# A change to a kernel

A Trainium2 kernel in raw Bass. Each change is traced through the code before it is run; then its result is given, and at the end why.

## The inputs

The reference program's inputs, by name, type and shape:

~~~text
dense_ctx: float32 [2048, 16]
ids: int32 [2048, 27]
tbl_0: float32 [1000, 128]
tbl_1: float32 [12500, 128]
tbl_2: float32 [125000, 128]
tbl_3: float32 [1250, 128]
tbl_4: float32 [1000, 128]
tbl_5: float32 [1250, 128]
tbl_6: float32 [1000, 128]
tbl_7: float32 [1250, 128]
tbl_8: float32 [1250, 128]
tbl_9: float32 [12500, 128]
tbl_10: float32 [12500, 128]
tbl_11: float32 [12500, 128]
tbl_12: float32 [1000, 128]
tbl_13: float32 [12500, 128]
tbl_14: float32 [1250, 128]
tbl_15: float32 [12500, 128]
tbl_16: float32 [12500, 128]
tbl_17: float32 [1000, 128]
tbl_18: float32 [1000, 128]
tbl_19: float32 [1250, 128]
tbl_20: float32 [12500, 128]
tbl_21: float32 [1250, 128]
tbl_22: float32 [1250, 128]
tbl_23: float32 [1250, 128]
tbl_24: float32 [1000, 128]
tbl_25: float32 [1250, 128]
tbl_26: float32 [1000, 128]
W_top1: float32 [367, 512]
b_top1: float32 [512]
W_top2: float32 [512, 256]
b_top2: float32 [256]
W_top3: float32 [256, 1]
~~~

## The kernel

This version passes the check below.

~~~python
import concourse.bass as bass
from concourse import mybir
F32 = mybir.dt.float32
F32R = mybir.dt.float32r
F16 = mybir.dt.float16
I32 = mybir.dt.int32
ALU = mybir.AluOpType
ACT = mybir.ActivationFunctionType
P = 128
QUAD = 32
NF = 27
D = 128
BATCH = 2048
TILES = BATCH // P
PAIRS = TILES // 2
CTX = 16
H1, H2 = 512, 256
C1, C2 = H1 // P, H2 // P
SG = 4
RG = 8
ROUNDS = P // (SG * RG)
HUBS = 3
X, Y, Z = HUBS, HUBS + (NF - HUBS) // 3, HUBS + 2 * (NF - HUBS) // 3
PLACES = NF + HUBS
NJ = NF - 1
PROWS = (SG - 1) * QUAD + PLACES
JS = 4
CTX_BLOCK = 4 * JS - 1
CTX_ROW = QUAD * (CTX_BLOCK // JS)
PACKING = [[(PLACES, 0, Z + 6, 4), (PLACES, 4, X + 4, 4), (PLACES, 8, Z, 4), (PLACES, 12, Z + 4, 3)],
           [(NF, 0, X, 4), (Z, 4, Y + 4, 3), (Z, 7, Z + 7, 1), (Y, 8, X, 4), (Y, 12, X + 4, 3)],
           [(Z, 0, Y, 4), (Y, 7, Y + 7, 1)]]
STEPS = len(PACKING)
PICKED = (17, 18, 26, 24, 0, 12)
NPICK = len(PICKED)
GATHERED = [f for f in range(NF) if f not in PICKED]
VOCAB = 1000
VP = 125
VC = VOCAB // VP
PARTS = 2
NHOT = 3
TG = 4
WITH_CTX = 3
SIZES = [TG, TG, TG, 1, TG, TG]
NTG = len(SIZES)
GROUPS = [GATHERED[sum(SIZES[:g]):sum(SIZES[:g + 1])] for g in range(NTG)]
assert sum(SIZES) == len(GATHERED) and SIZES[WITH_CTX] + 2 <= TG
FIRST_TILE = [("rows", 0), ("rows", 1), ("rows", 2), ("rows", 3), ("pick", 0), ("pick", 1),
              ("rows", 4), ("pick", 2), ("pick", 3), ("rows", 5), ("pick", 4), ("pick", 5)]
FIRST_OF_ALL = [("rows", 0), ("pick", 0), ("pick", 1), ("rows", 1), ("pick", 2), ("rows", 2),
                ("pick", 3), ("rows", 3), ("rows", 4), ("rows", 5), ("pick", 4), ("pick", 5)]
SECOND_TILE = [("rows", g) for g in range(NTG)]
BANKS = len(FIRST_TILE) + len(SECOND_TILE)
assert BANKS % 2 == 0
assert all(FIRST_OF_ALL.index(x) <= FIRST_TILE.index(x)
           for x in [("rows", NTG - 1)] + [("pick", k) for k in range(NPICK - NHOT, NPICK)])
def weight_runs():
    held = {}
    for n, block, column, count in [copied for step in PACKING for copied in step]:
        held.update({(p, block + k): (p % NF, (column + k) % NF) for p in range(n) for k in range(count)})
    where = {}
    for (p, block), (i, j) in sorted(held.items(), key=lambda x: x[1][0] > x[1][1]):
        if i != j:
            where.setdefault((min(i, j), max(i, j)), (p, block))
    assert len(where) == NF * (NF - 1) // 2
    left = {at: j * (j - 1) // 2 + i for (i, j), at in where.items()}
    out = []
    while left:
        found = []
        for (p, block), row in left.items():
            down = across = 1
            while left.get((p + down, block)) == row + down:
                down += 1
            while (block + across) % JS and left.get((p, block + across)) == row + across:
                across += 1
            found += [(row, down, p, block, False), (row, across, p, block, True)]
        row, count, p, block, across = max(found, key=lambda x: x[1])
        for k in range(count):
            del left[(p, block + k) if across else (p + k, block)]
        out.append((row, count, p, block, across))
    return out
def runs(features):
    out = []
    for k, f in enumerate(features):
        if out and out[-1][1] + out[-1][2] == f:
            out[-1] = (out[-1][0], out[-1][1], out[-1][2] + 1)
        else:
            out.append((k, f, 1))
    return out
def emb_count(i, h, kind, k):
    first = FIRST_OF_ALL if isinstance(i, int) and i == 0 else FIRST_TILE
    n = len(first) + SECOND_TILE.index((kind, k)) if h else first.index((kind, k))
    return BANKS * i + n + 1
def build(nc, dense_ctx, ids, tables, W1, b1, W2, b2, W3, out):
    ids_tiles = ids.rearrange("(p t) f -> p t f", t=TILES)
    ctx_tiles = dense_ctx.rearrange("(p t) c -> p t c", t=TILES)
    ids_rows = nc.dram_tensor("ids_rows", (NPICK, BATCH), F16, kind="Internal").ap()
    from contextlib import ExitStack
    stack = ExitStack()
    with stack:
        def sb(name, shape, dt=F32):
            return stack.enter_context(nc.sbuf_tensor(name, shape, dt))
        def ps(name, shape):
            return stack.enter_context(nc.psum_tensor(name, shape, F32))
        def sem(name):
            return stack.enter_context(nc.semaphore(name))
        ids_sb = [sb(f"ids_{h}", [P, NF], I32) for h in range(2)]
        ctx_sb = sb("ctx_sb", [P, 2, CTX])
        rows = [sb(f"rows_{h}", [P, len(GATHERED), D]) for h in range(2)]
        embT = sb("embT", [P, 2 * P, QUAD])
        dots = sb("dots", [P, JS, 2 * P])
        w1_sb = sb("w1_sb", [P, JS, H1])
        w2_sb = sb("w2_sb", [P, C1, H2])
        w3_sb = sb("w3_sb", [P, C2])
        b1_sb = sb("b1_sb", [P, C1])
        b2_sb = sb("b2_sb", [P, C2])
        h1_sb = sb("h1_sb", [P, C1, 2 * P])
        h2_sb = sb("h2_sb", [P, C2, 2 * P])
        y_sb = sb("y_sb", [P, TILES])
        ident = sb("ident", [P, P])
        ids_all = sb("ids_all", [P, TILES, NF], I32)
        ids_f32 = sb("ids_f32", [P, NPICK, TILES])
        ids_f16 = sb("ids_f16", [NPICK * TILES, P], F16)
        ids_bc = sb("ids_bc", [P, NPICK, BATCH], F16)
        row_of_i32 = sb("row_of_i32", [P, VC], I32)
        row_of = sb("row_of", [P, VC])
        stage = [sb(f"stage_{n}", [P, VC * D]) for n in range(2)]
        late_rows = rows[1][:, :, :].rearrange("p f d -> p (f d)")
        table_f32 = [stage[0][:, :], stage[1][:, :], late_rows[:, 0:VC * D], late_rows[:, VC * D:2 * VC * D],
                     stage[0][:, :], stage[1][:, :]]
        parts = sb("parts", [P, NPICK, PARTS, VC * D], F32R)
        hot = sb("hot", [P, NHOT, VC, 2 * P], F32R)
        pE = [ps(f"pE_{n}", [P, TG, P]) for n in range(2)]
        pG = [ps(f"pG_{n}", [P, RG, P]) for n in range(2)]
        pM = [ps(f"pM_{n}", [P, 2, 2 * P]) for n in range(2)]
        pY = pM[0][:, 1, 0:2]
        pI = pM[0][:, 0, 0:P]
        w_loaded = sem("w_loaded")
        ids_all_loaded = sem("ids_all_loaded")
        ids_cast = sem("ids_cast")
        ids_turned = sem("ids_turned")
        ids_f16_made = sem("ids_f16_made")
        ids_rows_stored = sem("ids_rows_stored")
        ids_bc_loaded = [sem(f"ids_bc_loaded_{n}") for n in range(2)]
        row_of_steps = sem("row_of_steps")
        table_loaded = [sem(f"table_loaded_{k}") for k in range(NPICK)]
        part_s = sem("part_s")
        part_v = sem("part_v")
        w1_zeroed = sem("w1_zeroed")
        ident_steps = sem("ident_steps")
        zeroed = sem("zeroed")
        ids_loaded = [sem(f"ids_loaded_{h}") for h in range(2)]
        ctx_loaded = sem("ctx_loaded")
        arrived = [[sem(f"arrived_{h}_{g}") for g in range(NTG)] for h in range(2)]
        rows_free = sem("rows_free")
        tiles_begun = sem("tiles_begun")
        hot_made = sem("hot_made")
        emb_ready = sem("emb_ready")
        emb_copied = sem("emb_copied")
        multiplied = sem("multiplied")
        packed_v = sem("packed_v")
        packed_s = sem("packed_s")
        dots_v = sem("dots_v")
        dots_s = sem("dots_s")
        h1_summed = sem("h1_summed")
        h1_v, h1_s = sem("h1_v"), sem("h1_s")
        h2_summed = sem("h2_summed")
        h2_v, h2_s = sem("h2_v"), sem("h2_s")
        y_summed = sem("y_summed")
        y_copied = sem("y_copied")
        stored = sem("stored")
        w1_runs = weight_runs()
        W_DMAS = len(w1_runs) + 1 + 4
        block = stack.enter_context(nc.Block())
        @block.sync
        def _(sp):
            def load_ids(h, i):
                sp.dma_start(ids_sb[h][:, :], ids_tiles[:, 2 * i + h, :]).then_inc(ids_loaded[h], 16)
            def load_ctx(i):
                sp.dma_start(ctx_sb[:, :, :], ctx_tiles[:, bass.ds(2 * i, 2), :]).then_inc(ctx_loaded, 16)
            def load_table(k):
                sp.dma_start(table_f32[k][0:VP, :], tables[PICKED[k]].rearrange("(p c) d -> p (c d)", c=VC))\
                  .then_inc(table_loaded[k], 16)
            sp.dma_start(ids_all[:, :, :], ids_tiles).then_inc(ids_all_loaded, 16)
            load_ids(0, 0)
            for k in range(3):
                load_table(k)
            sp.wait_ge(ids_f16_made, 1)
            sp.dma_start(ids_rows.rearrange("f (t p) -> (f t) p", p=P), ids_f16[:, :]).then_inc(ids_rows_stored, 16)
            load_table(3)
            sp.wait_ge(ids_rows_stored, 16)
            for at, to in ((0, 2 * P), (2 * P, BATCH)):
                sp.dma_start(ids_bc[:, :, at:to], ids_rows[:, at:to].partition_broadcast(P))\
                  .then_inc(ids_bc_loaded[at > 0], 16)
            load_ids(1, 0)
            load_ctx(0)
            for k in range(4, NPICK):
                sp.wait_ge(part_v, k - 3)
                load_table(k)
            sp.wait_ge(w1_zeroed, 1)
            for row, count, place, b, across in w1_runs:
                p, s = QUAD * (b // JS) + place, b % JS
                to = w1_sb[p:p + 1, s:s + count, :] if across else w1_sb[p:p + count, s, :]
                rows_of_w1 = W1[row:row + count, :]
                sp.dma_start(to, rows_of_w1.unsqueeze(0) if across else rows_of_w1).then_inc(w_loaded, 16)
            sp.dma_start(w1_sb[CTX_ROW:CTX_ROW + CTX, CTX_BLOCK % JS, :], W1[NF * (NF - 1) // 2:, :])\
              .then_inc(w_loaded, 16)
            sp.dma_start(w2_sb[:, :, :], W2.rearrange("(c p) n -> p c n", p=P)).then_inc(w_loaded, 16)
            sp.dma_start(w3_sb[:, :], W3.rearrange("(c p) o -> p (c o)", p=P),
                         allow_slow_non_contiguous=True).then_inc(w_loaded, 16)
            sp.dma_start(b1_sb[:, :], b1.rearrange("(c p) -> p c", p=P),
                         allow_slow_non_contiguous=True).then_inc(w_loaded, 16)
            sp.dma_start(b2_sb[:, :], b2.rearrange("(c p) -> p c", p=P),
                         allow_slow_non_contiguous=True).then_inc(w_loaded, 16)
            with sp.Fori(1, PAIRS) as i:
                for h in range(2):
                    sp.wait_ge(emb_ready, emb_count(i - 1, h, "rows", NTG - 1))
                    load_ids(h, i)
                load_ctx(i)
            sp.wait_ge(y_copied, PAIRS + 2)
            sp.dma_start(out.rearrange("(p t) o -> p (t o)", t=TILES), y_sb[:, :]).then_inc(stored, 16)
            sp.wait_ge(stored, 16)
        @block.gpsimd
        def _(pool):
            def gather_pair(i, first):
                for h in range(2):
                    if not first:
                        pool.wait_ge(emb_ready, emb_count(i - 1, h, "rows", NTG - 1))
                        pool.sem_inc(rows_free, 1)
                    if first and h == 1:
                        pool.wait_ge(part_v, 4)
                    pool.wait_ge(ids_loaded[h], 16 * i + 16)
                    pool.sem_inc(tiles_begun, 1)
                    for g in range(NTG):
                        for f in GROUPS[g]:
                            pool.indirect_dma_start(
                                rows[h][:, GATHERED.index(f), :], None, tables[f],
                                bass.IndirectOffsetOnAxis(ids_sb[h][:, f:f + 1], 0),
                            ).then_inc(arrived[h][g], 16)
            pool.memset(ident[:, :], 0.0).then_inc(ident_steps, 1)
            pool.iota(row_of_i32[:, :], [[1, VC]], base=0, channel_multiplier=VC).then_inc(row_of_steps, 1)
            pool.wait_ge(ident_steps, 1)
            pool.affine_select(out=ident[:, :], in_=ident[:, :], compare_op=ALU.not_equal, fill=1.0,
                               base=0, pattern=[[-1, P]], channel_multiplier=1).then_inc(ident_steps, 1)
            gather_pair(0, True)
            with pool.Fori(1, PAIRS) as i:
                gather_pair(i, False)
        @block.tensor
        def _(pe):
            def bank_free(n, i, first):
                if n >= 2 or not first:
                    pe.wait_ge(emb_copied, BANKS * i + n - 1)
            def transpose_group(h, g, n, i, first=False):
                pe.wait_ge(arrived[h][g], 16 * len(GROUPS[g]) * (i + 1))
                bank_free(n, i, first)
                for k, f in enumerate(GROUPS[g]):
                    last = nc.tensor.transpose(pE[n % 2][:, k, :], rows[h][:, GATHERED.index(f), :], ident[:, :])
                if g == WITH_CTX and h == 1:
                    pe.wait_ge(ctx_loaded, 16 * i + 16)
                    for k in range(2):
                        last = nc.tensor.transpose(pE[n % 2][0:CTX, TG - 2 + k, :], ctx_sb[:, k, :], ident[:, :])
                last.then_inc(emb_ready, 1)
            def pick(k, n, i, first=False):
                if first:
                    pe.wait_ge(part_v, k + 1)
                pe.wait_ge(hot_made, NPICK * i + k + 1)
                bank_free(n, i, first)
                for c in range(VC):
                    for part in range(PARTS):
                        last = nc.tensor.matmul(
                            pE[n % 2][:, 0:2, :].rearrange("p a b -> p (a b)"), parts[0:VP, k, part, D * c:D * c + D],
                            hot[0:VP, k % NHOT, c, :], start=(c + part == 0), stop=(c == VC - 1 and part == PARTS - 1))
                last.then_inc(emb_ready, 1)
            def multiply_round(h, k, i, first=False):
                if k == 0:
                    pe.wait_ge(emb_copied, BANKS * i + (len(FIRST_TILE), BANKS)[h])
                if not (first and k < 2):
                    pe.wait_ge(dots_v, 2 * ROUNDS * i + ROUNDS * h + k - 1)
                    pe.wait_ge(dots_s, 2 * ROUNDS * i + ROUNDS * h + k - 1)
                for n in range(RG):
                    s = P * h + SG * (RG * k + n)
                    last = nc.tensor.matmul(
                        pG[k % 2][0:PROWS, n, 0:SG * NJ],
                        embT[:, s:s + SG, :].rearrange("p s f -> p (s f)")[:, 0:PROWS],
                        embT[:, s:s + SG, X:X + NJ], start=True, stop=True)
                last.then_inc(multiplied, 1)
            def layer1(n, rounds, at=0, size=2 * P):
                pe.wait_ge(dots_v, rounds)
                pe.wait_ge(dots_s, rounds)
                pe.wait_ge(y_copied, n + 1)
                for c in range(C1):
                    for s in range(JS):
                        last = nc.tensor.matmul(pM[c // 2][:, c % 2, 0:size], w1_sb[:, s, P * c:P * c + P],
                                                dots[:, s, at:at + size], start=(s == 0), stop=(s == JS - 1))
                    if c % 2:
                        last.then_inc(h1_summed, 1)
            def layer2(n, size=2 * P):
                pe.wait_ge(h1_s, 2 * n + 2)
                pe.wait_ge(h1_v, 2 * n + 2)
                for c in range(C2):
                    for k in range(C1):
                        last = nc.tensor.matmul(pM[c][:, 0, 0:size], w2_sb[:, k, P * c:P * c + P], h1_sb[:, k, 0:size],
                                                start=(k == 0), stop=(k == C1 - 1))
                    last.then_inc(h2_summed, 1)
            def layer3(n, size=2 * P):
                pe.wait_ge(h2_s, n + 1)
                pe.wait_ge(h2_v, n + 1)
                for h in range(size // P):
                    for k in range(C2):
                        last = nc.tensor.matmul(pY[:, h:h + 1], h2_sb[:, k, P * h:P * h + P],
                                                w3_sb[:, k:k + 1], start=(k == 0), stop=(k == C2 - 1))
                last.then_inc(y_summed, 1)
            def first_tile(i, first):
                for n, (kind, k) in enumerate(FIRST_OF_ALL if first else FIRST_TILE):
                    if kind == "rows":
                        transpose_group(0, k, n, i, first)
                        if not first and k < ROUNDS:
                            multiply_round(1, k, i - 1)
                    else:
                        pick(k, n, i, first)
            def second_tile(i, first, last):
                for g in range(NTG):
                    transpose_group(1, g, len(FIRST_TILE) + g, i, first)
                    if g == 0 and not first:
                        layer1(i - 1, 2 * ROUNDS * i)
                    if 1 <= g < ROUNDS:
                        multiply_round(0, g - 1, i, first)
                    if g == 2 and not first:
                        layer2(i - 1)
                    if g == 3 and not first:
                        layer3(i - 1)
                    if g == (WITH_CTX if last else NTG - 1):
                        multiply_round(0, ROUNDS - 1, i, first)
                    if g == 4 and last:
                        layer1(i, 2 * ROUNDS * i + ROUNDS, 0, P)
            pe.wait_ge(ident_steps, 2)
            pe.wait_ge(ids_cast, 1)
            nc.tensor.transpose(pI[0:NPICK * TILES, :], ids_f32[:, :, :].rearrange("p f t -> p (f t)"), ident[:, :])\
                .then_inc(ids_turned, 1)
            first_tile(0, True)
            pe.wait_ge(zeroed, 2)
            second_tile(0, True, False)
            pe.wait_ge(w_loaded, 16 * W_DMAS)
            with pe.Fori(1, PAIRS - 1) as i:
                first_tile(i, False)
                second_tile(i, False, False)
            first_tile(PAIRS - 1, False)
            second_tile(PAIRS - 1, False, True)
            layer2(PAIRS - 1, P)
            multiply_round(1, 0, PAIRS - 1)
            multiply_round(1, 1, PAIRS - 1)
            layer3(PAIRS - 1, P)
            multiply_round(1, 2, PAIRS - 1)
            multiply_round(1, 3, PAIRS - 1)
            layer1(PAIRS, 2 * ROUNDS * PAIRS, P, P)
            layer2(PAIRS, P)
            layer3(PAIRS, P)
        def copy_dots(eng, copy, h, k, i, quadrants, packed, done):
            before = (2 * ROUNDS * i + ROUNDS * h + k) * (STEPS - 1) * len(quadrants)
            for step in range(STEPS):
                for at, q in enumerate(quadrants):
                    if step:
                        eng.wait_ge(packed, before + (step - 1) * len(quadrants) + at + 1)
                    s0 = P * h + SG * RG * k + q
                    for n, b, column, count in PACKING[step]:
                        r, slot, c = QUAD * (b // JS), b % JS, NJ * q + column - X
                        last = copy(
                            dots[r:r + n, slot:slot + count, s0:s0 + SG * RG - SG + 1:SG].rearrange("p j n -> p n j"),
                            pG[k % 2][QUAD * q:QUAD * q + n, :, c:c + count])
                    if step < STEPS - 1:
                        last.then_inc(packed, 1)
            last.then_inc(done, 1)
        def copy_embeddings(copy, bank, h, kind, k):
            if kind == "pick":
                f = PICKED[k]
                for place in (f, NF + f) if f < HUBS else (f,):
                    last = copy(embT[:, :, place], bank[:, 0:2, :].rearrange("p a b -> p (a b)"))
            else:
                if h == 1 and k == WITH_CTX:
                    copy(dots[CTX_ROW:CTX_ROW + CTX, CTX_BLOCK % JS, :], bank[0:CTX, TG - 2:TG, :].rearrange("p a b -> p (a b)"))
                hubs = [f for f in GROUPS[k] if f < HUBS]
                for at, f, count in runs(GROUPS[k]) + [(at, NF + f, count) for at, f, count in runs(hubs)]:
                    last = copy(embT[:, P * h:P * h + P, f:f + count].rearrange("p s f -> p f s"),
                                bank[:, at:at + count, :])
            last.then_inc(emb_copied, 1)
        @block.vector
        def _(dve):
            def make_hot(k, i, first):
                if k >= NHOT:
                    dve.wait_ge(emb_ready, emb_count(i, 0, "pick", k - NHOT))
                elif not first:
                    dve.wait_ge(emb_ready, emb_count(i - 1, 0, "pick", k + NHOT * ((NPICK - 1 - k) // NHOT)))
                for c in range(VC):
                    last = nc.vector.tensor_scalar(hot[0:VP, k % NHOT, c, :], ids_bc[0:VP, k, bass.ds(2 * P * i, 2 * P)],
                                                   row_of[0:VP, c:c + 1], None, ALU.is_equal)
                last.then_inc(hot_made, 1)
            def copy_round(h, k, i):
                dve.wait_ge(multiplied, 2 * ROUNDS * i + ROUNDS * h + k + 1)
                copy_dots(dve, nc.vector.tensor_copy, h, k, i, (0, 1), packed_v, dots_v)
            def relu1(n, size=2 * P):
                dve.wait_ge(h1_summed, 2 * n + 2)
                for c in (2, 3):
                    nc.vector.tensor_scalar(h1_sb[:, c, 0:size], pM[1][:, c % 2, 0:size], b1_sb[:, c:c + 1], 0.0,
                                            ALU.add, ALU.max).then_inc(h1_v, 1)
            def relu2(n, size=2 * P):
                dve.wait_ge(h2_summed, C2 * n + 2)
                nc.vector.tensor_scalar(h2_sb[:, 1, 0:size], pM[1][:, 0, 0:size], b2_sb[:, 1:2], 0.0,
                                        ALU.add, ALU.max).then_inc(h2_v, 1)
            def copy_y(n, at, size=2):
                dve.wait_ge(y_summed, n + 1)
                nc.vector.tensor_copy(y_sb[:, bass.ds(at, size)], pY[:, 0:size]).then_inc(y_copied, 1)
            def first_tile(i):
                for r in range(ROUNDS):
                    copy_round(1, r, i - 1)
                for k in range(NHOT, NPICK):
                    make_hot(k, i, False)
            def second_tile(i, last):
                if not last:
                    make_hot(0, i + 1, False)
                relu1(i - 1)
                copy_round(0, 0, i)
                copy_round(0, 1, i)
                if not last:
                    make_hot(1, i + 1, False)
                relu2(i - 1)
                copy_round(0, 2, i)
                copy_y(i - 1, 2 * (i - 1))
                if not last:
                    make_hot(2, i + 1, False)
                copy_round(0, 3, i)
            def second_part(k):
                dve.wait_ge(part_s, k + 1)
                nc.vector.tensor_tensor(parts[0:VP, k, 1, :], table_f32[k][0:VP, :], parts[0:VP, k, 0, :],
                                        ALU.subtract).then_inc(part_v, 1)
            nc.vector.memset(w1_sb[:, :, :], 0.0).then_inc(w1_zeroed, 1)
            dve.wait_ge(ids_all_loaded, 16)
            for k, f in enumerate(PICKED):
                last = nc.vector.tensor_copy(ids_f32[:, k, :], ids_all[:, :, f])
            last.then_inc(ids_cast, 1)
            dve.wait_ge(row_of_steps, 1)
            nc.vector.tensor_copy(row_of[:, :], row_of_i32[:, :]).then_inc(row_of_steps, 1)
            for k in range(4):
                second_part(k)
            dve.wait_ge(row_of_steps, 2)
            dve.wait_ge(ids_bc_loaded[0], 16)
            make_hot(0, 0, True)
            make_hot(1, 0, True)
            second_part(4)
            second_part(5)
            make_hot(2, 0, True)
            nc.vector.memset(embT[:, :, PLACES:QUAD], 0.0).then_inc(zeroed, 1)
            make_hot(3, 0, True)
            nc.vector.memset(dots[:, :, :], 0.0).then_inc(zeroed, 1)
            for k in range(4, NPICK):
                make_hot(k, 0, True)
            nc.vector.memset(y_sb[:, :], 0.0).then_inc(y_copied, 1)
            dve.wait_ge(zeroed, 2)
            dve.wait_ge(ids_bc_loaded[1], 16)
            for r in range(ROUNDS):
                copy_round(0, r, 0)
                if r < NHOT:
                    make_hot(r, 1, False)
            dve.wait_ge(w_loaded, 16 * W_DMAS)
            with dve.Fori(1, PAIRS - 1) as i:
                first_tile(i)
                second_tile(i, False)
            first_tile(PAIRS - 1)
            second_tile(PAIRS - 1, True)
            relu1(PAIRS - 1, P)
            relu2(PAIRS - 1, P)
            copy_round(1, 0, PAIRS - 1)
            copy_round(1, 1, PAIRS - 1)
            copy_y(PAIRS - 1, TILES - 2, 1)
            copy_round(1, 2, PAIRS - 1)
            copy_round(1, 3, PAIRS - 1)
            relu1(PAIRS, P)
            relu2(PAIRS, P)
            copy_y(PAIRS, TILES - 1, 1)
        @block.scalar
        def _(act):
            def copy_bank(h, n, kind, k, i):
                act.wait_ge(emb_ready, BANKS * i + n + 1)
                copy_embeddings(nc.scalar.copy, pE[n % 2], h, kind, k)
            def copy_round(h, k, i):
                act.wait_ge(multiplied, 2 * ROUNDS * i + ROUNDS * h + k + 1)
                copy_dots(act, nc.scalar.copy, h, k, i, (2, 3), packed_s, dots_s)
            def relu1(n, size=2 * P):
                act.wait_ge(h1_summed, 2 * n + 1)
                for c in (0, 1):
                    nc.scalar.activation(h1_sb[:, c, 0:size], pM[0][:, c, 0:size], ACT.Relu, bias=b1_sb[:, c:c + 1])\
                        .then_inc(h1_s, 1)
            def relu2(n, size=2 * P):
                act.wait_ge(h2_summed, C2 * n + 1)
                nc.scalar.activation(h2_sb[:, 0, 0:size], pM[0][:, 0, 0:size], ACT.Relu, bias=b2_sb[:, 0:1])\
                    .then_inc(h2_s, 1)
            def first_tile(i, first):
                for n, (kind, k) in enumerate(FIRST_OF_ALL if first else FIRST_TILE):
                    copy_bank(0, n, kind, k, i)
                    if kind == "rows" and not first and k < ROUNDS:
                        copy_round(1, k, i - 1)
            def second_tile(i, first, last):
                for g in range(NTG):
                    copy_bank(1, len(FIRST_TILE) + g, "rows", g, i)
                    if g == 0 and not first:
                        relu1(i - 1)
                    if 1 <= g < ROUNDS:
                        copy_round(0, g - 1, i)
                    if g == 2 and not first:
                        relu2(i - 1)
                    if g == (WITH_CTX if last else NTG - 1):
                        copy_round(0, ROUNDS - 1, i)
                    if g == 4 and last:
                        relu1(i, P)
            act.wait_ge(ids_turned, 1)
            nc.scalar.copy(ids_f16[:, :], pI[0:NPICK * TILES, :]).then_inc(ids_f16_made, 1)
            for k in range(NPICK):
                act.wait_ge(table_loaded[k], 16)
                nc.scalar.copy(parts[0:VP, k, 0, :], table_f32[k][0:VP, :]).then_inc(part_s, 1)
            first_tile(0, True)
            act.wait_ge(zeroed, 2)
            second_tile(0, True, False)
            act.wait_ge(w_loaded, 16 * W_DMAS)
            with act.Fori(1, PAIRS - 1) as i:
                first_tile(i, False)
                second_tile(i, False, False)
            first_tile(PAIRS - 1, False)
            second_tile(PAIRS - 1, False, True)
            relu2(PAIRS - 1, P)
            for r in range(ROUNDS):
                copy_round(1, r, PAIRS - 1)
            relu1(PAIRS, P)
            relu2(PAIRS, P)
_TABLES = [f"tbl_{f}" for f in range(NF)]
_INS = ["dense_ctx", "ids", *_TABLES, "W_top1", "b_top1", "W_top2", "b_top2", "W_top3"]
def kernel(**inputs):
    import numpy as _np
    import concourse.bacc as _bacc
    from concourse import mybir as _mybir
    from concourse.bass_utils import run_bass_kernel_spmd as _run
    nc = _bacc.Bacc("TRN2", target_bir_lowering=False, num_devices=1)
    arrays, aps = {}, {}
    for name in _INS:
        a = _np.ascontiguousarray(inputs[name])
        arrays[f"in_{name}_dram"] = a
        aps[name] = nc.dram_tensor(f"in_{name}_dram", a.shape, _mybir.dt.from_np(a.dtype), kind="ExternalInput").ap()
    out = nc.dram_tensor("out_0_dram", (BATCH, 1), _mybir.dt.float32, kind="ExternalOutput").ap()
    build(nc, aps["dense_ctx"], aps["ids"], [aps[t] for t in _TABLES], aps["W_top1"], aps["b_top1"],
          aps["W_top2"], aps["b_top2"], aps["W_top3"], out)
    r = _run(nc, [arrays], core_ids=[0])
    return r.results[0]["out_0_dram"]
~~~

## The check

Each version is built for the chip and then run in the instruction-level simulator with its race detector on. The run must end, and the outputs must be finite and agree with the reference within bounds. A version can fail by a data race, a semaphore race, a deadlock, NaN or inf, wrong values, a read of memory that it has not written, or a refusal by the build. The simulator fills memory that was never written with NaN and refuses most reads of bytes that still belong to an earlier tile. The race detector takes semaphore waits and drains, with what follows from them, as order. Queue order serves between TensorE's matmuls and transposes, except in the row-tile case below; on another engine it does not order a compute instruction's write after an earlier compute instruction's read, whatever the distance. It also counts as data races, when nothing orders them, two engines on one PSUM bank and 32-partition quadrant, reads included; two matmuls from different row tiles of one tiling mode into one bank and quadrant; and two Pool instructions in which different Q7 cores both read or both write the same 16 partitions, the cores being counted from each operand's start partition. A wait on an engine's compute instruction covers its earlier compute instructions. Most reads of SBUF or PSUM bytes last written under another tensor's name are refused, padding included.

## Change 1, to the kernel above

~~~diff
--- before.py
+++ after.py
@@ -31,7 +31,7 @@
            [(NF, 0, X, 4), (Z, 4, Y + 4, 3), (Z, 7, Z + 7, 1), (Y, 8, X, 4), (Y, 12, X + 4, 3)],
            [(Z, 0, Y, 4), (Y, 7, Y + 7, 1)]]
 STEPS = len(PACKING)
-PICKED = (17, 18, 26, 24, 0, 12)
+PICKED = (17, 18, 26, 24, 0, 12, 6)
 NPICK = len(PICKED)
 GATHERED = [f for f in range(NF) if f not in PICKED]
 VOCAB = 1000
@@ -40,16 +40,14 @@
 PARTS = 2
 NHOT = 3
 TG = 4
-WITH_CTX = 3
-SIZES = [TG, TG, TG, 1, TG, TG]
-NTG = len(SIZES)
-GROUPS = [GATHERED[sum(SIZES[:g]):sum(SIZES[:g + 1])] for g in range(NTG)]
-assert sum(SIZES) == len(GATHERED) and SIZES[WITH_CTX] + 2 <= TG
-FIRST_TILE = [("rows", 0), ("rows", 1), ("rows", 2), ("rows", 3), ("pick", 0), ("pick", 1),
-              ("rows", 4), ("pick", 2), ("pick", 3), ("rows", 5), ("pick", 4), ("pick", 5)]
-FIRST_OF_ALL = [("rows", 0), ("pick", 0), ("pick", 1), ("rows", 1), ("pick", 2), ("rows", 2),
-                ("pick", 3), ("rows", 3), ("rows", 4), ("rows", 5), ("pick", 4), ("pick", 5)]
-SECOND_TILE = [("rows", g) for g in range(NTG)]
+NTG = len(GATHERED) // TG
+assert NTG * TG == len(GATHERED)
+GROUPS = [GATHERED[TG * g:TG * g + TG] for g in range(NTG)]
+FIRST_TILE = [("rows", 0), ("rows", 1), ("pick", 0), ("rows", 2), ("pick", 1), ("rows", 3), ("pick", 2),
+              ("pick", 3), ("rows", 4), ("pick", 4), ("pick", 5), ("pick", 6)]
+FIRST_OF_ALL = [("rows", 0), ("rows", 1), ("pick", 0), ("pick", 1), ("rows", 2), ("pick", 2), ("rows", 3),
+                ("pick", 3), ("rows", 4), ("pick", 4), ("pick", 5), ("pick", 6)]
+SECOND_TILE = [("rows", 0), ("contexts", 0), *(("rows", g) for g in range(1, NTG))]
 BANKS = len(FIRST_TILE) + len(SECOND_TILE)
 assert BANKS % 2 == 0
 assert all(FIRST_OF_ALL.index(x) <= FIRST_TILE.index(x)
@@ -121,13 +119,12 @@
         ids_all = sb("ids_all", [P, TILES, NF], I32)
         ids_f32 = sb("ids_f32", [P, NPICK, TILES])
         ids_f16 = sb("ids_f16", [NPICK * TILES, P], F16)
-        ids_bc = sb("ids_bc", [P, NPICK, BATCH], F16)
+        ids_bc = sb("ids_bc", [P, NPICK, 2 * P], F16)
         row_of_i32 = sb("row_of_i32", [P, VC], I32)
         row_of = sb("row_of", [P, VC])
-        stage = [sb(f"stage_{n}", [P, VC * D]) for n in range(2)]
+        stage = [sb(f"stage_{n}", [P, VC * D]) for n in range(NPICK - 2)]
         late_rows = rows[1][:, :, :].rearrange("p f d -> p (f d)")
-        table_f32 = [stage[0][:, :], stage[1][:, :], late_rows[:, 0:VC * D], late_rows[:, VC * D:2 * VC * D],
-                     stage[0][:, :], stage[1][:, :]]
+        table_f32 = [late_rows[:, 0:VC * D], late_rows[:, VC * D:2 * VC * D], *(x[:, :] for x in stage)]
         parts = sb("parts", [P, NPICK, PARTS, VC * D], F32R)
         hot = sb("hot", [P, NHOT, VC, 2 * P], F32R)
         pE = [ps(f"pE_{n}", [P, TG, P]) for n in range(2)]
@@ -141,7 +138,7 @@
         ids_turned = sem("ids_turned")
         ids_f16_made = sem("ids_f16_made")
         ids_rows_stored = sem("ids_rows_stored")
-        ids_bc_loaded = [sem(f"ids_bc_loaded_{n}") for n in range(2)]
+        ids_bc_loaded = sem("ids_bc_loaded")
         row_of_steps = sem("row_of_steps")
         table_loaded = [sem(f"table_loaded_{k}") for k in range(NPICK)]
         part_s = sem("part_s")
@@ -181,6 +178,9 @@
             def load_table(k):
                 sp.dma_start(table_f32[k][0:VP, :], tables[PICKED[k]].rearrange("(p c) d -> p (c d)", c=VC))\
                   .then_inc(table_loaded[k], 16)
+            def load_ids_bc(i):
+                sp.dma_start(ids_bc[:, :, :], ids_rows[:, bass.ds(2 * P * i, 2 * P)].partition_broadcast(P))\
+                  .then_inc(ids_bc_loaded, 16)
             sp.dma_start(ids_all[:, :, :], ids_tiles).then_inc(ids_all_loaded, 16)
             load_ids(0, 0)
             for k in range(3):
@@ -189,13 +189,10 @@
             sp.dma_start(ids_rows.rearrange("f (t p) -> (f t) p", p=P), ids_f16[:, :]).then_inc(ids_rows_stored, 16)
             load_table(3)
             sp.wait_ge(ids_rows_stored, 16)
-            for at, to in ((0, 2 * P), (2 * P, BATCH)):
-                sp.dma_start(ids_bc[:, :, at:to], ids_rows[:, at:to].partition_broadcast(P))\
-                  .then_inc(ids_bc_loaded[at > 0], 16)
+            load_ids_bc(0)
             load_ids(1, 0)
             load_ctx(0)
             for k in range(4, NPICK):
-                sp.wait_ge(part_v, k - 3)
                 load_table(k)
             sp.wait_ge(w1_zeroed, 1)
             for row, count, place, b, across in w1_runs:
@@ -217,6 +214,8 @@
                     sp.wait_ge(emb_ready, emb_count(i - 1, h, "rows", NTG - 1))
                     load_ids(h, i)
                 load_ctx(i)
+                sp.wait_ge(hot_made, NPICK * i)
+                load_ids_bc(i)
             sp.wait_ge(y_copied, PAIRS + 2)
             sp.dma_start(out.rearrange("(p t) o -> p (t o)", t=TILES), y_sb[:, :]).then_inc(stored, 16)
             sp.wait_ge(stored, 16)
@@ -228,7 +227,7 @@
                         pool.wait_ge(emb_ready, emb_count(i - 1, h, "rows", NTG - 1))
                         pool.sem_inc(rows_free, 1)
                     if first and h == 1:
-                        pool.wait_ge(part_v, 4)
+                        pool.wait_ge(part_v, 2)
                     pool.wait_ge(ids_loaded[h], 16 * i + 16)
                     pool.sem_inc(tiles_begun, 1)
                     for g in range(NTG):
@@ -251,14 +250,16 @@
                 if n >= 2 or not first:
                     pe.wait_ge(emb_copied, BANKS * i + n - 1)
             def transpose_group(h, g, n, i, first=False):
-                pe.wait_ge(arrived[h][g], 16 * len(GROUPS[g]) * (i + 1))
+                pe.wait_ge(arrived[h][g], 16 * TG * (i + 1))
                 bank_free(n, i, first)
                 for k, f in enumerate(GROUPS[g]):
                     last = nc.tensor.transpose(pE[n % 2][:, k, :], rows[h][:, GATHERED.index(f), :], ident[:, :])
-                if g == WITH_CTX and h == 1:
-                    pe.wait_ge(ctx_loaded, 16 * i + 16)
-                    for k in range(2):
-                        last = nc.tensor.transpose(pE[n % 2][0:CTX, TG - 2 + k, :], ctx_sb[:, k, :], ident[:, :])
+                last.then_inc(emb_ready, 1)
+            def transpose_contexts(n, i, first):
+                pe.wait_ge(ctx_loaded, 16 * i + 16)
+                bank_free(n, i, first)
+                for h in range(2):
+                    last = nc.tensor.transpose(pE[n % 2][0:CTX, h, :], ctx_sb[:, h, :], ident[:, :])
                 last.then_inc(emb_ready, 1)
             def pick(k, n, i, first=False):
                 if first:
@@ -319,8 +320,11 @@
                     else:
                         pick(k, n, i, first)
             def second_tile(i, first, last):
-                for g in range(NTG):
-                    transpose_group(1, g, len(FIRST_TILE) + g, i, first)
+                for n, (kind, g) in enumerate(SECOND_TILE, len(FIRST_TILE)):
+                    if kind == "contexts":
+                        transpose_contexts(n, i, first)
+                        continue
+                    transpose_group(1, g, n, i, first)
                     if g == 0 and not first:
                         layer1(i - 1, 2 * ROUNDS * i)
                     if 1 <= g < ROUNDS:
@@ -329,7 +333,7 @@
                         layer2(i - 1)
                     if g == 3 and not first:
                         layer3(i - 1)
-                    if g == (WITH_CTX if last else NTG - 1):
+                    if g == (NTG - 2 if last else NTG - 1):
                         multiply_round(0, ROUNDS - 1, i, first)
                     if g == 4 and last:
                         layer1(i, 2 * ROUNDS * i + ROUNDS, 0, P)
@@ -375,9 +379,10 @@
                 f = PICKED[k]
                 for place in (f, NF + f) if f < HUBS else (f,):
                     last = copy(embT[:, :, place], bank[:, 0:2, :].rearrange("p a b -> p (a b)"))
+            elif kind == "contexts":
+                last = copy(dots[CTX_ROW:CTX_ROW + CTX, CTX_BLOCK % JS, :],
+                            bank[0:CTX, 0:2, :].rearrange("p a b -> p (a b)"))
             else:
-                if h == 1 and k == WITH_CTX:
-                    copy(dots[CTX_ROW:CTX_ROW + CTX, CTX_BLOCK % JS, :], bank[0:CTX, TG - 2:TG, :].rearrange("p a b -> p (a b)"))
                 hubs = [f for f in GROUPS[k] if f < HUBS]
                 for at, f, count in runs(GROUPS[k]) + [(at, NF + f, count) for at, f, count in runs(hubs)]:
                     last = copy(embT[:, P * h:P * h + P, f:f + count].rearrange("p s f -> p f s"),
@@ -390,8 +395,10 @@
                     dve.wait_ge(emb_ready, emb_count(i, 0, "pick", k - NHOT))
                 elif not first:
                     dve.wait_ge(emb_ready, emb_count(i - 1, 0, "pick", k + NHOT * ((NPICK - 1 - k) // NHOT)))
+                if k == 0:
+                    dve.wait_ge(ids_bc_loaded, 16 * i + 16)
                 for c in range(VC):
-                    last = nc.vector.tensor_scalar(hot[0:VP, k % NHOT, c, :], ids_bc[0:VP, k, bass.ds(2 * P * i, 2 * P)],
+                    last = nc.vector.tensor_scalar(hot[0:VP, k % NHOT, c, :], ids_bc[0:VP, k, :],
                                                    row_of[0:VP, c:c + 1], None, ALU.is_equal)
                 last.then_inc(hot_made, 1)
             def copy_round(h, k, i):
@@ -412,7 +419,9 @@
             def first_tile(i):
                 for r in range(ROUNDS):
                     copy_round(1, r, i - 1)
-                for k in range(NHOT, NPICK):
+                    if r:
+                        make_hot(NHOT + r - 1, i, False)
+                for k in range(NHOT + ROUNDS - 1, NPICK):
                     make_hot(k, i, False)
             def second_tile(i, last):
                 if not last:
@@ -442,20 +451,16 @@
             for k in range(4):
                 second_part(k)
             dve.wait_ge(row_of_steps, 2)
-            dve.wait_ge(ids_bc_loaded[0], 16)
-            make_hot(0, 0, True)
-            make_hot(1, 0, True)
-            second_part(4)
-            second_part(5)
-            make_hot(2, 0, True)
-            nc.vector.memset(embT[:, :, PLACES:QUAD], 0.0).then_inc(zeroed, 1)
-            make_hot(3, 0, True)
-            nc.vector.memset(dots[:, :, :], 0.0).then_inc(zeroed, 1)
-            for k in range(4, NPICK):
+            for k in range(NPICK):
                 make_hot(k, 0, True)
+                if k + 4 < NPICK:
+                    second_part(k + 4)
+                if k == 3:
+                    nc.vector.memset(embT[:, :, PLACES:QUAD], 0.0).then_inc(zeroed, 1)
+                if k == 4:
+                    nc.vector.memset(dots[:, :, :], 0.0).then_inc(zeroed, 1)
             nc.vector.memset(y_sb[:, :], 0.0).then_inc(y_copied, 1)
             dve.wait_ge(zeroed, 2)
-            dve.wait_ge(ids_bc_loaded[1], 16)
             for r in range(ROUNDS):
                 copy_round(0, r, 0)
                 if r < NHOT:
@@ -499,15 +504,17 @@
                     if kind == "rows" and not first and k < ROUNDS:
                         copy_round(1, k, i - 1)
             def second_tile(i, first, last):
-                for g in range(NTG):
-                    copy_bank(1, len(FIRST_TILE) + g, "rows", g, i)
+                for n, (kind, g) in enumerate(SECOND_TILE, len(FIRST_TILE)):
+                    copy_bank(1, n, kind, g, i)
+                    if kind == "contexts":
+                        continue
                     if g == 0 and not first:
                         relu1(i - 1)
                     if 1 <= g < ROUNDS:
                         copy_round(0, g - 1, i)
                     if g == 2 and not first:
                         relu2(i - 1)
-                    if g == (WITH_CTX if last else NTG - 1):
+                    if g == (NTG - 2 if last else NTG - 1):
                         copy_round(0, ROUNDS - 1, i)
                     if g == 4 and last:
                         relu1(i, P)
~~~

### Trace

1. Hunks in order.
- `PICKED` gains feature 6, so `NPICK`=7 and `GATHERED` has 20 entries.
- `NTG`=5 and every group has 4. The two tile orders are rewritten, and `SECOND_TILE` gains `("contexts", 0)`, so `BANKS` = 12+6 = 18.
- `ids_bc` shrinks to one pair's 256 columns. `stage` becomes 5 buffers. Tables 0 and 1 sit in `late_rows`, tables 2 to 6 in `stage`.
- `ids_bc_loaded` becomes a single semaphore. `load_ids_bc(i)` is added, issued once before the SP loop and at the end of each SP trip.
- The SP wait on `part_v` before tables 4 and up is removed. The Pool's wait becomes `part_v` 2.
- PE, ACT and `copy_embeddings` get a separate contexts bank. The last pair's round 3 stays at g=3.
- DVE: `make_hot` waits on `ids_bc_loaded` at k=0 and reads `ids_bc[.., k, :]`. The hot builds in `first_tile` and the prologue are reordered.

2. Constants and space. `FIRST_TILE` has 5 rows and 7 picks. Rows 4 is at index 8 in both orders, and picks 4, 5, 6 at 9, 10, 11 in both, so the assert holds. 18 is even.
Bytes per partition that changed: rows 2×10240, ids_bc 7×256×2=3584, stage 5×4096=20480, parts 7×2×1024×4=57344, ids_f32 448. With embT 32768, hot 24576, w1 8192, and dots, w2, h1 at 4096 each, the whole is 185208 bytes. The Trainium skill's SBUF page gives about 208 KiB usable. `late_rows` needs 2048 of 2560 floats. `pI[0:112]` fits 128 partitions. All of this fits.

3. Can a table or gather overwrite an unread table? Each `stage` buffer is loaded once, so the removed SP wait guarded a reuse that is gone. Rows of h=1 overlay tables 0 and 1. Their last reader is `second_part(1)`, which raises `part_v` to 2 and itself waited for `part_s` 2, so ACT's reads are covered too. `pool.wait_ge(part_v, 2)` closes this.

4. Hot slots. For k=0, the last use in the previous pair is 0+3*(6//3)=6; for k=1 it is 1+3*(5//3)=4; for k=2 it is 5. These match picks 6, 4 and 5. Within a pair, k≥3 waits for pick k-3. The slots are guarded.

5. Contexts bank. The copy into `dots` for pair i must follow layer 1 of pair i-1. PE issues g=0, then `layer1(i-1, ...)`, then the contexts transposes, whose `emb_ready` ACT waits for; a wait on an engine's compute instruction covers its earlier compute instructions. `ctx_sb` is reloaded after `emb_count(i-1, 1, "rows", 4)`, the 18th bank, later than contexts at the 14th. For the first pair ACT waits `zeroed` 2. Ordered.

6. Does `load_ids_bc(i)` overwrite ids still being compared? It waits `hot_made` ≥ 7i, which is every hot of pair i-1. The reader's `wait_ge(ids_bc_loaded, 16 * i + 16)` at k=0 covers the later k of that pair on the same engine. No race. The DMA, however, stands behind two other SP waits in the same trip: `sp.wait_ge(emb_ready, emb_count(i - 1, h, "rows", NTG - 1))` for h=0 and h=1. The h=1 value is 18i, the very last bank of pair i-1. The question is whether DVE needs the new ids before PE can reach that bank.

7. Pair 0. DVE does `copy_round(0, 0, 0)`, then `make_hot(0, 1)`, which waits for `ids_bc_loaded` 32. SP trip 1 needs `emb_ready` 18. PE `second_tile(0, True, False)` goes g0, contexts, g1, round 0, g2, round 1, g3, round 2, g4. Round 2 needs `dots_v` ≥ 1, which DVE gave before blocking, and `dots_s` ≥ 1 from ACT. The g4 transposes (n=17) need `emb_copied` ≥ 16, from ACT alone. `emb_ready` reaches 18 before round 3, which needs `dots_v` ≥ 2. SP then sees `hot_made` 7 and loads ids of pair 1. Pair 0 gets through.

8. Pair 1, first tile. DVE: round (1,0), round (1,1), hot 3 (waits pick 0), round (1,2), hot 4 (waits pick 1), round (1,3), hot 5 (waits pick 2), hot 6 (waits pick 3). PE: rows0, rows1, pick0, rows2, pick1, rows3, pick2, each with hots 0 to 2 already made; round (1,2) needs `dots_v` 5 and round (1,3) needs 6, both reachable. Pick 3 needs `hot_made` 11, which is hot 3. Picks 4 to 6 follow. `hot_made` becomes 14 and this half runs.

9. Pair 1, second tile. DVE `second_tile(1, False)` starts with `make_hot(0, 2, False)`, before `relu1(0)`. It waits for `ids_bc_loaded` ≥ 16*2+16 = 48. Only SP trip 2 supplies this, after `emb_ready` ≥ `emb_count(1, 1, "rows", 4)` = 18+12+5+1 = 36.
PE: g0 gives `emb_ready` 31, then `layer1(0)` (`dots_v` 8, `y_copied` 1, both met); contexts 32; g1 33; `multiply_round(0, 0, 1)` needs `dots_v` 7; g2 34; `multiply_round(0, 1, 1)` needs 8. Then at g==2 comes `layer2(0)`: `pe.wait_ge(h1_v, 2 * n + 2)` asks for 2.
`h1_v` is raised only by DVE's `relu1`, and the first call, `relu1(0)`, stands behind the blocked `make_hot(0, 2)`. `h1_v` is 0.

10. The cycle: DVE waits for SP's third id load; SP waits for `emb_ready` 36; PE stops at 34 waiting for `h1_v` 2; that increment is behind DVE's wait. Can another party break it? ACT gives only `h1_s`, and Pool only waits and gathers. The `ids_bc_loaded` increments by then total 32 (calls 0 and 1). Nothing breaks it. Earlier in the chain `hot_made` 14 is already met, so the `emb_ready` wait alone holds SP.

11. Remaining place: in the last pair, round 3 at g=3 needs `dots_v` of round 1, and `layer1` at g=4 waits for all four. That is consistent between PE and ACT, though the run never gets there.

12. Weighing. Space, hot slots, table overlay and the contexts bank all hold. The id-load cycle in pair 1's second tile depends on no timing: each engine blocks in program order at a count that cannot be met. No earlier race or bad read was found in pair 0 or pair 1's first tile. The forecast is a hang with PE at `layer2(0)`, DVE at `make_hot(0, 2)` and SP in trip 2.

Verdict before the run: it deadlocks (chance of passing: 3 in 100).

### Result

The version failed with a data race.

~~~text
RaceCondition: Single-core race (core 0)
WRITE(embT) without proper synchronization with prior op READ(embT) which is PE instruction #232, but this WRITE is only synchronized with PE instructions through #227.
Prior Instruction I-792 :  PE Matmult wait:S[dots_s]>=R[PE_tmp_788] out=[dt.float32@pG_0_set:[[1024, 126], [1, 104]]] in=[dt.float32@embT_set+6147:[[8192, 128], [32, 4], [1, 26]], dt.float32@embT_set+6144:[[8192, 128], [1, 126]]] start_tensor_calc=True stop_tensor_calc=True tile_size=(128, 128) tile_position=(0, 0) 
Current Instruction I-2852 : ACT TensorCopy wait:S[emb_ready]>=R[Activation_tmp_2849] out=[dt.float32@embT_set+17:[[8192, 128], [32, 256]]] in=[dt.float32@pE_0_set:[[512, 128], [1, 256]]]  update:S[emb_copied]++1
~~~

## Trying a fix

The ACT copy of pick 0 writes embT place 17 for all 256 samples; PE #232 reads embT from 6144 = 32 * 192, the first matmul of multiply_round(1, 2, i - 1). Rounds follow rows k, but the new FIRST_TILE puts pick 0 after rows 1. From pick 0's last matmul, #227, four rows 2 transposes reach #231, then #232 reads. emb_ready covers only #227; picks 0 and 1 can overwrite the previous pair before rounds 2 and 3. A repair can put every pick behind all four rounds; reordering FIRST_TILE does so without another semaphore. The deadlock of steps 9 and 10 is real too: load_ids_bc must precede SP's emb_ready waits, since DVE needs those ids before relu1.

~~~diff
--- before.py
+++ after.py
@@ -44,5 +44,5 @@
 assert NTG * TG == len(GATHERED)
 GROUPS = [GATHERED[TG * g:TG * g + TG] for g in range(NTG)]
-FIRST_TILE = [("rows", 0), ("rows", 1), ("pick", 0), ("rows", 2), ("pick", 1), ("rows", 3), ("pick", 2),
+FIRST_TILE = [("rows", 0), ("rows", 1), ("rows", 2), ("rows", 3), ("pick", 0), ("pick", 1), ("pick", 2),
               ("pick", 3), ("rows", 4), ("pick", 4), ("pick", 5), ("pick", 6)]
 FIRST_OF_ALL = [("rows", 0), ("rows", 1), ("pick", 0), ("pick", 1), ("rows", 2), ("pick", 2), ("rows", 3),
@@ -211,10 +211,10 @@
                          allow_slow_non_contiguous=True).then_inc(w_loaded, 16)
             with sp.Fori(1, PAIRS) as i:
+                sp.wait_ge(hot_made, NPICK * i)
+                load_ids_bc(i)
                 for h in range(2):
                     sp.wait_ge(emb_ready, emb_count(i - 1, h, "rows", NTG - 1))
                     load_ids(h, i)
                 load_ctx(i)
-                sp.wait_ge(hot_made, NPICK * i)
-                load_ids_bc(i)
             sp.wait_ge(y_copied, PAIRS + 2)
             sp.dma_start(out.rearrange("(p t) o -> p (t o)", t=TILES), y_sb[:, :]).then_inc(stored, 16)
~~~

Pick 0's emb_ready now follows round (1, 3), so every pick's copy is ordered after the old reads. That round needs dots_v and dots_s of round (1, 1), the first given before DVE waits in make_hot(3), the second before ACT waits for pick 0's bank, so no cycle forms. Rows 4 and picks 4 to 6 keep their indices, and space is unchanged. At the head of a trip, SP needs only hot_made 7i from the previous pair, which also guards ids_bc. A fault beyond pair 1 remains the main risk. Chance of passing: 88 in 100.

The patched version passed the check.

The run confirms that the two moves together pass, though nothing was run on a chip. The reorder cures the race and gives up the picks placed between rows 1 and rows 3. The deadlock hunk was never tested alone. The cause's "`load_ids_bc` must precede SP's emb_ready waits" is too strong: only the h=1 wait, for 36, closes the cycle; the h=0 wait, for 27, is met, so the load could also stand between them.

## Why change 1 failed

The deciding rule is the check's: a wait on an engine's compute instruction covers that one and its earlier compute instructions, never later ones. Before the change, rows 0 to 3 stood ahead of pick 0 in `FIRST_TILE`, which protected the old reads.

A chip would be harmed (not run). In the failing order rows 3, at n=5, waits for `emb_copied` 18i+4, which includes pick 0's bank. Round 3 therefore always multiplies the new pair's feature 17 into the old pair's dots.

The trace in hindsight. Step 8 went wrong. It walked "rows0, rows1, pick0, rows2, pick1, rows3, pick2" only for semaphore counts and never asked which embT columns ACT writes for pick 0. `embT[:, :, place]` set beside `s = P * h + SG * (RG * k + n)` with h=1 shows the overlap. Step 12's "No earlier race or bad read was found" rested on that gap. Step 5 tested only the contexts copy.

The cycle in steps 6 to 10 recounts correctly, but it lies in pair 1's second tile, after the racing first tile, and no run showed it by itself. The patched version lacks it: SP issues `load_ids_bc(i)` at the head of the trip, after `hot_made` 7i alone.

To carry over. When a bank order is changed in a software-pipelined loop, take each copy's full destination range and check that every read left over from the previous trip is covered by a wait that the copy stands behind, or by an explicit drain if the read is on the copy's own engine: a wait covers the read if it is that wait's compute instruction, an earlier compute instruction on the same engine, or one that this engine had already waited for, itself or through other engines. The wait may be the one that releases the copy or another one.
